# A change to a kernel

A Trainium2 kernel in raw Bass. Each change is traced through the code before it is run; then its result is given, and at the end why.

## The inputs

From the reference program:

~~~python
kernel_name = 'mk_lm_tower_d1_tok_ids768_r4_644d17'
~~~

The reference program's inputs, by name, type and shape:

~~~text
x: int32 [32, 256]
L0_tok_embedding: float32 [8000, 192]
L0_tok_pos_enc: float32 [256, 192]
L0_tok_ln_g: float32 [4, 192]
L0_tok_ln_b: float32 [4, 192]
L0_tok_Win: float32 [4, 384, 192]
L0_tok_b_in: float32 [4, 384]
L0_tok_convw: float32 [4, 192, 4]
L0_tok_convb: float32 [4, 192]
L0_tok_Wd: float32 [4, 192, 192]
L0_tok_bd: float32 [4, 192]
L0_tok_WB: float32 [4, 192, 192]
L0_tok_bB: float32 [4, 192]
L0_tok_WC: float32 [4, 192, 192]
L0_tok_bC: float32 [4, 192]
L0_tok_Wout: float32 [4, 192, 192]
L0_tok_bout: float32 [4, 192]
L0_attn_wq: float32 [192, 192]
L0_attn_bq: float32 [192]
L0_attn_wk: float32 [192, 192]
L0_attn_bk: float32 [192]
L0_attn_wv: float32 [192, 192]
L0_attn_bv: float32 [192]
L0_attn_wo: float32 [192, 192]
L0_attn_bo: float32 [192]
L0_ffn_weight_t: int8 [192, 192]
L0_ffn_bias: float32 [192]
~~~

## The kernel

This version passes the check below. Parts that the changes do not touch are left out, as marked.

~~~python
from contextlib import ExitStack
import numpy as np
import concourse.bass as bass
from concourse import mybir
F32 = mybir.dt.float32
I32 = mybir.dt.int32
U32 = mybir.dt.uint32
BF16 = mybir.dt.bfloat16
ALU = mybir.AluOpType
ACT = mybir.ActivationFunctionType
AX = mybir.AxisListType.X
P = 128
D = 192
HI, LO = 128, 64
S = 256
CT = 4
NV = 12
(V_G, V_B, V_BU, V_BV, V_W0, V_W1, V_W2, V_W3, V_CB, V_BD, V_BB, V_BC) = range(NV)
UV_H, UV_L, UV_V, UV_COLS = 0, 128, 256, 384
# ... lines 20 to 23 left out
R = 4
# ... lines 25 to 34 left out
def build(nc, tokens, embedding, pos_enc, w_uv_d, w_z_d, w_o_d, gain_d, vec_d, bout, w_qkv_d, b_qkv_d, w_out_d,
          b_out_d, w_ffn_d, b_ffn_d, rope_d, out):
    L = w_uv_d.shape[1]
# ... lines 38 to 41 left out
    FIRST, BUFFERS = 10, 4
    with ExitStack() as ctx:
# ... lines 44 to 47 left out
        def sem(name):
            return ctx.enter_context(nc.semaphore(name))
        vec = sb("vec", [P, L, 2, NV])
        gain = sb("gain", [P, L, 3, 2])
# ... lines 52 to 74 left out
        emb = rows_memory.enter_context(nc.sbuf_tensor("emb", [P, BUFFERS, CT * D], F32))
        raw_qkv = emb[:, 0:3, 0:3 * D]
        layers_memory = ctx.enter_context(ExitStack())
        def sa(name, shape, dt=F32):
            return layers_memory.enter_context(nc.sbuf_tensor(name, shape, dt))
        raw_uv = sa("raw_uv", [P, 3, UV_COLS])
        raw_z = sa("raw_z", [P, 2, Z_COLS])
        gain_rows = sa("gain_rows", [P, 2, P])
        sums = sa("sums", [P, 2, UV_COLS])
# ... lines 84 to 89 stand in the diff
        w_z_rest = sa("w_z_rest", [P, 2, 2, Z_COLS], F32R)
        ucr_h = sa("ucr_h", [P, 2, 2 * S], F32R)
        ucr_l = sa("ucr_l", [P, 2, 2 * S], F32R)
        ucr_r = sa("ucr_r", [P, 2, 2 * S], F32R)
        w_o = sa("w_o", [P, L, 2, D])
        stats = sa("stats", [P, CT, 6])
        mv = sa("mv", [P, CT, 2])
        lnt = sa("lnt", [P, 3, CT])
        rstd = sa("rstd", [P, 2, CT])
        u_h = sa("u_h", [P, 2, S + 3])
        u_l = sa("u_l", [P, S + 3])
        uc_h = sa("uc_h", [P, 2, 2, S])
        uc_l = sa("uc_l", [P, 2, S])
        sv_h = sa("sv_h", [P, 2, 2 * S])
        sv_l = sa("sv_l", [P, 2, S])
        dc_h = sa("dc_h", [P, 2, 2, S])
        dc_l = sa("dc_l", [P, 2, S])
        inp_h = sa("inp_h", [P, 2, S])
        inp_l = sa("inp_l", [P, S])
        hs_h = sa("hs_h", [P, 2, S])
        hs_l = sa("hs_l", [P, S])
        cb_l = sa("cb_l", [P, 2, S])
        hc_h = sa("hc_h", [P, 2 * S])
        hc_l = sa("hc_l", [P, S])
        ysb = sa("ysb", [P, 2, CT])
# ... lines 115 to 141 left out
        (B_UH, B_ZH, B_BH, B_BL, B_VH, B_UVL, B_ZCL, B_CH) = [banks[i // 2][:, i % 2, :] for i in range(8)]
# ... lines 143 to 157 left out
        s_first = [sem(f"s_first{k}") for k in range(FIRST)]
        s_rows = [sem(f"s_rows{k}") for k in range(2)]
        s_pos = sem("s_pos")
        s_wo = sem("s_wo")
        s_bo = [sem(f"s_bo{k}") for k in range(2)]
        s_layer = [sem(f"s_layer{l}") for l in range(L)]
        gain_spread = sem("gain_spread")
        sums_step = sem("sums_step")
        sums_ready = sem("sums_ready")
# ... lines 167 to 172 stand in the diff
        qkv_means = sem("qkv_means")
        qkv_centred = sem("qkv_centred")
        qkv_rounded = sem("qkv_rounded")
        qkv_split = sem("qkv_split")
        stats_done = sem("stats_done")
        var_ready = sem("var_ready")
        ln_step = sem("ln_step")
        rstd_ready = sem("rstd_ready")
        xs_rounded = sem("xs_rounded")
# ... lines 182 to 222 left out
        def half(b):
            return slice(b * LO, (b + 1) * LO)
# ... lines 225 to 242 left out
                            l * NCH + base - lag + 2 * j, l, base - lag + 2 * j, (base - lag) % 2), l, None)
                for m in range(l * NCH + last, (l + 1) * NCH):
                    step(lambda lag, m=m: item(m - lag), l, m - l * NCH)
            for m in range(ITEMS, ITEMS + 3):
                step(lambda lag, m=m: item(m - lag), L, m - ITEMS)
        def item(n):
            return (n, n // NCH, n % NCH, n % 2) if 0 <= n < ITEMS else None
        def first_of_layer(it):
            return isinstance(it[0], int) and it[2] == 0
# ... lines 252 to 258 stand in the diff
        def prepared(l, k, place):
            return l + 1 if k == place + (PREP_LATER if l == 0 else 0) and l + 1 < L else None
        SEQ = NT // 2
        LEAD2 = 10
        EARLY = 2
        def steps2(eng, step):
            for m in range(EARLY, LEAD2):
                step(lambda lag, m=m: m if lag is None else seq(m - lag))
            with eng.Fori(0, (SEQ - LEAD2) // 2) as j:
# ... lines 268 to 276 left out
        B_W, B_S, B_ST, B_OT, B_OT2 = (B_VH, B_UVL), (B_BH, B_BL), (B_UH, B_ZH), B_ZCL, B_CH
# ... lines 278 to 288 left out
        def _(sp):
            sp.dma_start(tok_i[:], tokens).then_inc(s_tok, 16)
            sp.dma_start(pos[:], pos_enc.rearrange("(h p) d -> p h d", p=P)).then_inc(s_pos, 16)
            sp.dma_start(gain[:], gain_d).then_inc(s_w, 16)
            sp.dma_start(vec[:], vec_d).then_inc(s_w, 16)
            def layer_loads(l):
                wait(sp, w_split, 4 * l)
                sp.dma_start(raw_uv[:], w_uv_d[:, l]).then_inc(s_layer[l], 16)
# ... lines 297 to 310 left out
            for k, (lo, hi) in enumerate(((0, P), (P, D))):
# ... lines 312 to 344 left out
        def _(pool):
# ... lines 346 to 350 left out
            def fetch(n):
# ... lines 352 to 355 left out
                for k in range(CT):
# ... lines 357 to 362 left out
                    else:
                        nc.gpsimd.indirect_dma_start(out=x[:, row * D:(row + 1) * D], out_offset=None, in_=embedding,
                                                     in_offset=of_row, compute_op=ALU.add).then_inc(s_rows[s], 16)
            for k, value in enumerate((EPS, -0.5, 1.5)):
                nc.gpsimd.memset(const[:, k, :], value).then_inc(s_zero, 1)
            def split_weights(l):
                s = l % 2
                pool.wait_ge(w_rounded, 5 * (l + 1))
                for k in range(2):
                    nc.gpsimd.tensor_tensor(w_uv_rest[:, s, k, :], raw_uv[:, k, :], w_uv[:, s, k, :].bitcast(F32),
                                            ALU.subtract).then_inc(w_split, 1)
                for k in range(2):
                    nc.gpsimd.tensor_tensor(w_z_rest[:, s, k, :], raw_z[:, k, :], w_z[:, s, k, :].bitcast(F32),
                                            ALU.subtract).then_inc(w_split, 1)
            def weight_sums(l):
                pool.wait_ge(means_done, l)
                pool.wait_ge(s_layer[l], W_LAYER)
                for j in range(2):
                    nc.gpsimd.tensor_tensor(sums[:, j, :], raw_uv[:, 0, :],
                                            gain[:, l, 0, j:j + 1].broadcast_to([P, UV_COLS]), ALU.mult
                                            ).then_inc(sums_step, 1)
                    nc.gpsimd.tensor_tensor(sums_low[:, j, :], raw_uv[0:LO, 1, :],
                                            gain[0:LO, l, 1, j:j + 1].broadcast_to([LO, UV_COLS]), ALU.mult
                                            ).then_inc(sums_step, 1)
                for j in range(2):
# ... lines 388 to 393 stand in the diff
                    return
                n, l, c, s = it
                ve, y, a = lnt[:, 0, :], lnt[:, 1, :], lnt[:, 2, :]
                wait(pool, var_ready, n + 1)
                wait(pool, xs_ready, n - 1)
                nc.gpsimd.tensor_tensor(ve, mv[:, :, 1], const[:, 0, :], ALU.add).then_inc(ln_step, 1)
                wait(pool, ln_step, LN * n + 1)
                nc.gpsimd.tensor_tensor(y, ve, const[:, 1, :], ALU.pow).then_inc(ln_step, 1)
                wait(pool, ln_step, LN * n + 2)
                nc.gpsimd.tensor_tensor(a, y, y, ALU.mult).then_inc(ln_step, 1)
                wait(pool, ln_step, LN * n + 3)
                nc.gpsimd.tensor_tensor(a, a, ve, ALU.mult).then_inc(ln_step, 1)
                wait(pool, ln_step, LN * n + 4)
                nc.gpsimd.tensor_tensor(a, a, const[:, 1, :], ALU.mult).then_inc(ln_step, 1)
                wait(pool, ln_step, LN * n + 5)
                nc.gpsimd.tensor_tensor(a, a, const[:, 2, :], ALU.add).then_inc(ln_step, 1)
                wait(pool, ln_step, LN * n + 6)
                nc.gpsimd.tensor_tensor(rstd[:, s, :], y, a, ALU.mult).then_inc(rstd_ready, 1)
            def bias_rows(it, prompt):
# ... lines 413 to 419 left out
                rows = x[:, bass.ds(c * CT * D, CT * D)].rearrange("p (k d) -> p k d", d=D)
                nc.gpsimd.tensor_tensor(rows, rows, bo_row[:, l, :][:, None, :].broadcast_to([P, CT, D]),
                                        ALU.add).then_inc(x_biased, 1)
# ... lines 423 to 430 left out
            def add_rows(n, bias, sem_):
                r = x[:, bass.ds(n * 2 * D, 2 * D)].rearrange("p (k d) -> p k d", d=D)
                nc.gpsimd.tensor_tensor(r, r, bias[:][:, None, :].broadcast_to([P, 2, D]), ALU.add).then_inc(sem_, 1)
            def inverse_deviation2(m):
# ... lines 435 to 440 left out
                nc.gpsimd.tensor_tensor(ve, mv2[:, :, 1], const[:, 0, :], ALU.add).then_inc(ln2_step, 1)
# ... lines 442 to 444 left out
                nc.gpsimd.tensor_tensor(a, y, y, ALU.mult).then_inc(ln2_step, 1)
                wait(pool, ln2_step, LN * m + 3)
                nc.gpsimd.tensor_tensor(a, a, ve, ALU.mult).then_inc(ln2_step, 1)
                wait(pool, ln2_step, LN * m + 4)
                nc.gpsimd.tensor_tensor(a, a, const[:, 1, :], ALU.mult).then_inc(ln2_step, 1)
                wait(pool, ln2_step, LN * m + 5)
                nc.gpsimd.tensor_tensor(a, a, const[:, 2, :], ALU.add).then_inc(ln2_step, 1)
                wait(pool, ln2_step, LN * m + 6)
                nc.gpsimd.tensor_tensor(rstd2[:], y, a, ALU.mult).then_inc(rstd2_ready, 1)
# ... lines 454 to 457 left out
            def round_rows2(it):
# ... lines 459 to 461 left out
                nc.gpsimd.tensor_tensor(xs1[:, s, :, 0:D], x[:, bass.ds(n * 2 * D, 2 * D)].rearrange("p (k d) -> p k d", d=D),
                                        rstd2[:, 0:2][:, :, None].broadcast_to([P, 2, D]), ALU.mult
                                        ).then_inc(xs1_rounded, 1)
            def rotate(it, t):
# ... lines 466 to 469 left out
                for i in range(2):
                    nc.gpsimd.tensor_tensor(rot[:, 0, :, i, :], w[:, :, 1 - i, :],
                                            rope[:, 1, t, i, :][:, None, :].broadcast_to([P, 2 * H, R]), ALU.mult)
                nc.gpsimd.tensor_tensor(rot[:, 1], w,
                                        rope[:, 0, t][:, None, :, :].broadcast_to([P, 2 * H, 2, R]),
                                        ALU.mult).then_inc(roped, 1)
                wait(pool, roped, 4 * n + 2 * t + 1)
                nc.gpsimd.tensor_tensor(w, rot[:, 0], rot[:, 1], ALU.add).then_inc(roped, 1)
            def low_parts(s, t):
                for o, at_ in ((0, DH), (1, 2 * DH)):
                    last = nc.gpsimd.tensor_tensor(
                        parts[:, s, t, o, :, at_:at_ + DH],
                        qk_rows[:, s, t, o * D:(o + 1) * D].rearrange("p (h d) -> p h d", d=DH),
                        parts[:, s, t, o, :, 0:DH].bitcast(F32), ALU.subtract)
# ... lines 484 to 490 left out
            def step(at, l, k):
# ... lines 492 to 500 left out
                    if k == NCH - 3:
                        bias_rows(at(1), True)
                    if k == NCH - 2:
                        bias_rows(at(1), True)
                        bias_rows(at(0), True)
                    if k == NCH - 1:
                        bias_rows(at(0), True)
                else:
                    inverse_deviation(at(-1))
# ... lines 510 to 515 stand in the diff
                    inverse_deviation2(0)
                    rounded_there(0, seq(0))
                    round_rows2(seq(0))
                    pool.wait_ge(s_w2, W2_ALL)
                elif l == L and k == 1:
                    pool.wait_ge(xn1_ready, 1)
                    add_rows(0, b_out, x1_biased)
                    inverse_deviation2(1)
                    rounded_there(1, seq(1))
# ... lines 525 to 535 left out
            def step2(at):
# ... lines 537 to 542 left out
                if it is not None:
# ... lines 544 to 546 left out
                    nc.gpsimd.tensor_tensor(
                        v_aug[:, s, :, :, 0:DH], v_rows[:, s].rearrange("p k (h d) -> p k h d", d=DH),
                        b_qkv[:, 2 * D:3 * D].rearrange("p (h d) -> p h d", d=DH)[:, None].broadcast_to([P, 2, H, DH]),
                        ALU.add).then_inc(v_placed, 1)
# ... lines 551 to 572 left out
        def _(pe):
# ... lines 574 to 578 left out
            def means(l):
                pe.wait_ge(s_layer[l], W_LAYER)
                pe.wait_ge(gain_spread, 2)
                nc.tensor.matmul(B_VH[:, 0:UV_COLS], gain_rows[:, 0, :], raw_uv[:, 0, :], start=True, stop=False)
                nc.tensor.matmul(B_VH[:, 0:UV_COLS], gain_rows[0:LO, 1, :], raw_uv[0:LO, 1, :], start=False, stop=True)
                for g in range(3):
                    c = slice(g * P, (g + 1) * P)
                    o = B_VH[:, UV_COLS + g:UV_COLS + g + 1]
                    nc.tensor.matmul(o, raw_uv[:, 0, c], gain[:, l, 0, 1:2], start=True, stop=False)
                    last = nc.tensor.matmul(o, raw_uv[0:LO, 1, c], gain[0:LO, l, 1, 1:2], start=False, stop=True)
                last.then_inc(means_done, 1)
            def means_of_sums(l):
                pe.wait_ge(mean_spread, 1)
                pe.wait_ge(sums_ready, 2 * l)
                nc.tensor.matmul(B_ZCL[:, 0:UV_COLS], gain_rows[:, 0, :], sums[:, 0, :], start=True, stop=True)
                for g in range(3):
                    last = nc.tensor.matmul(B_ZCL[:, UV_COLS + g:UV_COLS + g + 1], sums[:, 1, g * P:(g + 1) * P],
                                            ones[:, 0:1], start=True, stop=True)
                last.then_inc(means_done, 1)
            def uv_product(l, col, out):
                c, s = slice(col, col + HI), l % 2
                passes = ((w_uv[:, s, 0, c], ht[0]), (w_uv[:, s, 1, c], ht[1]), (w_uv[:, s, 2, c], ht[2]),
                          (w_uv_rest[:, s, 0, c], ht[0]), (w_uv_rest[:, s, 1, c], ht[1]))
                for k, (w, r) in enumerate(passes):
                    last = nc.tensor.matmul(out[:], w, r[:], start=(k == 0), stop=(k == len(passes) - 1))
                return last
            def z_product(l, col, b, out):
                c, s = slice(col, col + HI), l % 2
                passes = ((w_z[:, s, 0, c], ucr_h), (w_z[:, s, 1, c], ucr_l), (w_z[:, s, 0, c], ucr_r),
                          (w_z_rest[:, s, 0, c], ucr_h), (w_z_rest[:, s, 1, c], ucr_l))
                for k, (w, r) in enumerate(passes):
                    last = nc.tensor.matmul(out[:], w, r[:, b, :], start=(k == 0), stop=(k == len(passes) - 1))
                return last
            def full_passes(l, col, s, q, out, last):
                c, w_s = slice(col, col + HI), l % 2
                passes = ((w_z[:, w_s, 0, c], ucr_h), (w_z[:, w_s, 1, c], ucr_l), (w_z[:, w_s, 0, c], ucr_r),
                          (w_z_rest[:, w_s, 0, c], ucr_h))
                for k, (w, r) in enumerate(passes):
                    done = nc.tensor.matmul(out, w, r[:, s, q], start=False, stop=last and k == len(passes) - 1,
                                            skip_group_check=True)
                return done
# ... lines 620 to 623 left out
            def seq_of(bank, b):
                return bank[:, b * S:(b + 1) * S]
            def low_passes(it, part):
# ... lines 627 to 629 left out
                if part == 0:
# ... lines 631 to 633 left out
                elif part == 1:
# ... lines 635 to 641 left out
            def uv(it):
                if it is None:
                    return
                n, l, c, s = it
                if first_of_layer(it):
                    pe.wait_ge(w_split, 4 * l + 2)
                wait(pe, ht_ready, n + 1)
                wait(pe, sv_l_ready, n)
                uv_product(l, UV_L, B_UVL).then_inc(ul_done, 1)
                wait(pe, sv_ready, n)
# ... lines 652 to 658 stand in the diff
                if first_of_layer(it):
                    pe.wait_ge(w_split, 4 * (l + 1))
                wait(pe, uc_ready, n + 1)
# ... lines 662 to 670 stand in the diff
                    return
                n, l, c, s = it
                wait(pe, xs_ready, n + 1)
                wait(pe, inp_step, 2 * (n - 2))
                for g in range(3):
                    if g == 2:
                        wait(pe, hc_step, 2 * (n - 2) - 1)
                    for k in range(CT):
                        last = nc.tensor.transpose(B_T[g][:, k * P:(k + 1) * P].bitcast(F32R),
                                                   xs[:, k, g * P:(g + 1) * P], identr[:])
                last.then_inc(t_done, 1)
            def rows(it, beside):
                if it is None:
                    for part in range(3):
                        low_passes(beside, part)
# ... lines 686 to 695 left out
                def high(k):
                    return slice(k * P, (k + 1) * P)
                def low(k):
                    return slice((k % 2) * P, (k % 2 + 1) * P)
                for k in range(CT):
                    if k == 2:
                        wait(pe, dh_ready, ahead(n, 2))
                    nc.tensor.matmul(out(k, False), sv_h[:, s, high(k)], w_o[:, l, 0, :], start=(k % 2 == 0), stop=False,
                                     skip_group_check=True)
                wait(pe, hc_step, 2 * (n + 1))
                for k in range(CT):
                    nc.tensor.matmul(out(k, True), hc_h[:, high(k)], ones[:, 0:1], start=False, stop=False,
                                     skip_group_check=True)
                low_passes(beside, 0)
                for k in (0, 2, 1, 3):
                    nc.tensor.matmul(out(k, False), sv_l[half(k // 2), s, low(k)], w_o[half(k // 2), l, 1, :],
                                     start=False, stop=True, skip_group_check=True)
                low_passes(beside, 1)
                for k in (0, 2, 1, 3):
                    last = nc.tensor.matmul(out(k, True), hc_l[half(k // 2), low(k)], ones[half(k // 2), 0:1],
# ... lines 716 to 718 left out
            def b_c(it):
# ... lines 720 to 722 left out
                both = slice(0, 2 * S)
                full_passes(l, B_H, s, both, B_BH[:], True)
                full_passes(l, B_LOW[0], s, slice(0, S), B_BL[:, 0:S], False)
                full_passes(l, B_LOW[1], s, slice(S, 2 * S), B_BL[:, 0:S], True).then_inc(b_done, 1)
                full_passes(l, C_H, s, both, B_CH[:], True).then_inc(c_done, 1)
            def qkv_mean(part):
                lo, hi = QKV_COLS[part]
                pe.wait_ge(s_w2, W2_ALL)
                pe.wait_ge(mean_spread, 1)
                nc.tensor.matmul(B_ZCL[:, 0:hi - lo], gain_rows[:, 0, :], raw_qkv[:, 0, lo:hi], start=True, stop=False)
                nc.tensor.matmul(B_ZCL[:, 0:hi - lo], gain_rows[0:LO, 1, :], raw_qkv[0:LO, 1, lo:hi], start=False,
                                 stop=True).then_inc(qkv_means, 1)
            means(0)
            def rows_turned(src, dst, idn):
                for k in range(2):
                    nc.tensor.transpose(dst[:, k * P:(k + 1) * P], src[:, k, 0:HI], idn)
                for k in range(2):
                    last = nc.tensor.transpose(dst[0:LO, S + k * P:S + (k + 1) * P], src[:, k, HI:D], idn)
                return last
            def both_rows_times(turned, w, cols, dst):
# ... lines 743 to 745 left out
                for k in range(2):
                    last = nc.tensor.matmul(dst[:, k * D:(k + 1) * D], turned[0:LO, S + k * P:S + (k + 1) * P],
                                            w[0:LO, 1, cols], start=False, stop=True, skip_group_check=True)
# ... lines 749 to 760 left out
            def scores(it, g):
# ... lines 762 to 766 left out
                for t in range(2):
                    for j in range(2):
                        q = slice(HS * j, HS * j + HS)
# ... lines 770 to 772 left out
            def scores_t(m, it, g):
# ... lines 774 to 784 left out
                for t in range(2):
                    for j in range(2):
                        q = slice(HS * j, HS * j + HS)
# ... lines 788 to 790 left out
            def values(it, p):
# ... lines 792 to 798 left out
                bank, c = ((B_OT, 0), (B_OT, S), (B_OT2, 0))[p]
                for t in range(2):
                    for h in range(4):
                        last = nc.tensor.matmul(bank[32 * h:32 * h + 32, c:c + S], v_aug[:, s, t, 4 * p + h, :],
# ... lines 803 to 815 left out
            def turn_x1(it, second):
# ... lines 817 to 820 left out
                for k, (t_, g_) in enumerate(X1_PARTS[4:] if second else X1_PARTS[:4]):
# ... lines 822 to 824 left out
            def qkv_product(t_, cols, dst):
                passes = ((0, w_qkv[:, 0, cols]), (1, w_qkv[:, 1, cols]), (2, w_qkv[:, 2, cols]),
                          (0, w_qkv_rest[:, 0, cols]), (1, w_qkv_rest[:, 1, cols]))
                for k, (g_, w) in enumerate(passes):
                    last = nc.tensor.matmul(dst, h1_t[:, t_, g_, :], w, start=(k == 0), stop=(k == len(passes) - 1))
                return last
            def project_qk(it, t):
# ... lines 832 to 835 left out
                qkv_product(t, slice(0, 2 * D), B_QK[t][:, 0:2 * D]).then_inc(qk_done, 1)
            def project_v(it):
# ... lines 838 to 840 left out
                for t in range(2):
                    last = qkv_product(t, slice(2 * D, 3 * D), B_V[:, t * D:(t + 1) * D])
# ... lines 843 to 858 left out
            def project_o(it):
# ... lines 860 to 863 left out
                both_rows_times(or_t, w_out, slice(0, D), B_WO).then_inc(wo_done, 1)
# ... lines 865 to 870 left out
            def feed_forward(it):
                if it is None:
                    return
                n, s = it
                wait(pe, xt_saved, n + 1)
                both_rows_times(xq_t, w_ffn, slice(0, D), B_FF).then_inc(ff_done, 1)
            def emptied(at, lag, sem_, count, add):
                it = at(lag)
                if it is not None:
                    wait(pe, sem_, count * it[0] + add)
            def step(at, l, k):
                first = l == L and k == 2
# ... lines 883 to 889 stand in the diff
                    pe.wait_ge(sv_ready, ITEMS)
                    turn_x1(seq(0), False)
                    turn_x1(seq(0), True)
                rows(at(4), at(3))
                if first:
                    project_qk(seq(0), 0)
                b_c(at(3))
                if first:
                    project_qk(seq(0), 1)
# ... lines 899 to 905 left out
                if (to := prepared(l, k, PREP_MEANS)) is not None:
                    wait(pe, decay_ready, at(3)[0] + 1)
                    means_of_sums(to)
            steps(pe, step)
            def step2(at):
# ... lines 911 to 913 left out
                if early:
                    rows(item(ITEMS - 1), None)
# ... lines 916 to 972 left out
        def _(act):
            act.wait_ge(s_ident, 2)
            act.activation(table[:], ident[:, 0:1], ACT.Sigmoid)
            act.activation(identr[:], ident[:], ACT.Identity).then_inc(s_identr, 1)
            act.wait_ge(s_w, 32)
            act.wait_ge(s_pad, 2)
            act.wait_ge(s_nbd, 1)
            def round_weights(l):
                s = l % 2
                wait(act, c_done, (l - 1) * NCH)
                act.wait_ge(s_layer[l], W_LAYER)
# ... lines 984 to 989 stand in the diff
                return vec[:, l, part, which:which + 1]
            def save_u(it, part):
                if it is None:
                    return
                n, l, c, s = it
                if part:
                    wait(act, ul_done, n + 1)
                    wait(act, taps, 6 * n)
                    for b in range(2):
                        last = act.activation(u_l[half(b), 3:3 + S], B_UVL[0:LO, b * S:(b + 1) * S], ACT.Identity,
                                              bias=v(l, 1, V_BU)[0:LO])
                    last.then_inc(u_saved, 1)
                else:
                    wait(act, uh_done, n + 1)
                    wait(act, taps, 6 * n - 1)
                    act.activation(u_h[:, :, 3:3 + S], B_UH[:].rearrange("p (b t) -> p b t", b=2), ACT.Identity,
                                   bias=v(l, 0, V_BU)).then_inc(u_saved, 1)
            def first_tap(it, part):
# ... lines 1008 to 1010 left out
                if part:
                    wait(act, uc_ready, n - 1)
                    wait(act, inp_step, 2 * (n - 1))
                    for b in range(2):
                        last = act.activation(uc_l[half(b), s], B_UVL[0:LO, b * S:(b + 1) * S], ACT.Identity,
                                              scale=v(l, 1, V_W3)[0:LO], bias=v(l, 1, V_CB)[0:LO])
                    last.then_inc(tap_first_l, 1)
                else:
                    act.activation(uc_h[:, s], B_UH[:].rearrange("p (b t) -> p b t", b=2), ACT.Identity,
                                   scale=v(l, 0, V_W3), bias=v(l, 0, V_CB)).then_inc(tap_first_h, 1)
            def decay(it):
# ... lines 1022 to 1029 left out
                for b in range(2):
                    act.activation(dc_l[half(b), s], B_ZCL[0:LO, b * S:(b + 1) * S], ACT.Sigmoid, scale=-1.0,
                                   bias=v(l, 1, V_BD)[0:LO])
            def save_c(it):
# ... lines 1034 to 1037 left out
                for b in range(2):
                    last = act.activation(cb_l[half(b), s], B_ZCL[LO:P, b * S:(b + 1) * S], ACT.Identity,
                                          bias=v(l, 1, V_BC)[LO:P])
                last.then_inc(decay_ready, 1)
            def save_turned(it):
# ... lines 1043 to 1047 left out
                for g in range(3):
                    last = act.activation(ht[g][:], B_T[g][:], ACT.Identity)
                last.then_inc(ht_ready, 1)
            def round_rows(it):
# ... lines 1052 to 1056 left out
                for k in range(CT):
                    last = act.activation(xs[:, k, 0:D], x[:, tile_of(c, k)], ACT.Identity, scale=rstd[:, s, k:k + 1])
                last.then_inc(xs_rounded, 1)
            def round_uc(it):
# ... lines 1061 to 1065 left out
                for b in range(2):
                    last = act.activation(ucr_l[half(b), s, b * S:(b + 1) * S], uc_l[half(b), s], ACT.Identity)
                last.then_inc(uc_rounded, 1)
                wait(act, taps, 6 * n + 6)
                act.activation(ucr_h[:, s, :], uc_h[:, s].rearrange("p b t -> p (b t)"), ACT.Identity
                               ).then_inc(uc_rounded, 1)
            def gates(it):
# ... lines 1073 to 1077 left out
                for b in range(2):
                    last = act.activation(sv_l[half(b), s, :], B_UVL[LO:P, b * S:(b + 1) * S], ACT.Sigmoid,
                                          bias=v(l, 1, V_BV)[LO:P])
                last.then_inc(sv_l_ready, 1)
                act.activation(sv_h[:, s, :], B_VH[:], ACT.Sigmoid, bias=v(l, 0, V_BV)).then_inc(sv_ready, 1)
            round_weights(0)
            round_rows(item(0))
            def turned(src, dst, t_sem, n, done):
                wait(act, t_sem, n + 1)
                act.activation(dst[:, 0:S], src[:, 0:S], ACT.Identity)
                act.activation(dst[0:LO, S:2 * S], src[0:LO, S:2 * S], ACT.Identity).then_inc(done, 1)
            def save_x1(n, second):
                wait(act, t1_done, 2 * n + (2 if second else 1))
                parts_ = h1_t[:].rearrange("p t g r -> p (t g r)")
                act.activation(parts_[:, 4 * P:6 * P] if second else parts_[:, 0:4 * P],
                               B_H2[:, S:2 * S] if second else B_H1[:], ACT.Identity).then_inc(h1_ready, 1)
# ... lines 1094 to 1102 left out
            def save_heads(it, g):
# ... lines 1104 to 1108 left out
                act.activation(q_t[:, s, g, :], B_HEADS[g][:, 0:S], ACT.Identity)
                act.activation(k_t[:, s, g, :], B_HEADS[g][:, S:2 * S], ACT.Identity).then_inc(tr_saved, 1)
            def high_parts(it, t):
# ... lines 1112 to 1116 left out
                for o, at_ in ((0, (0, 2 * DH)), (1, (0, DH))):
                    for a_ in at_:
                        last = act.activation(parts[:, s, t, o, :, a_:a_ + DH],
                                              qk_rows[:, s, t, o * D:(o + 1) * D].rearrange("p (h d) -> p h d", d=DH),
                                              ACT.Identity)
                last.then_inc(hi_ready, 1)
            def save_max(it):
                if it is None:
                    return
                n, s = it
                wait(act, mt_done, n + 1)
                wait(act, mt_placed[s], 16 * (n - s))
                act.activation(mx_t[:, s, :], B_MT[0:H, 0:S], ACT.Identity, scale=-1.0).then_inc(mt_saved, 1)
            def save_o(it):
                if it is None:
                    return
                n, s = it
# ... lines 1134 to 1140 stand in the diff
                first_tap(at(2), 0)
                decay(at(3))
                save_turned(at(1))
                if l == 0 and k is not None and k <= OPENING:
                    save_c(at(3))
                    gates(at(2))
                    round_uc(at(2))
                    if k > 0:
                        round_rows(at(0))
# ... lines 1150 to 1154 left out
                if (to := prepared(l, k, PREP_ROUND)) is not None:
                    round_weights(to)
                if l == L - 1 and k == QKV_ROUND:
                    act.wait_ge(qkv_centred, 6)
                    for p in range(3):
                        act.activation(w_qkv[:, p, :], raw_qkv[:, p, :], ACT.Identity).then_inc(qkv_rounded, 1)
                if l == L and k == 0:
                    act.wait_ge(s_w2, W2_ALL)
                    act.activation(w_ffn[:, 0, :], w_ffn_words[:, 0, :].bitcast(I8), ACT.Identity)
                    act.activation(w_ffn[0:LO, 1, :], w_ffn_words[0:LO, 1, :].bitcast(I8), ACT.Identity)
                    act.activation(identb[:], ident[:], ACT.Identity).then_inc(s_identb, 1)
# ... lines 1166 to 1200 left out
        def _(dve):
# ... lines 1202 to 1206 left out
            nc.vector.tensor_scalar(tok_n[:], tok_f[:], 0.0, float(V), ALU.is_lt, ALU.mult).then_inc(s_tokstep, 1)
            dve.wait_ge(s_tokstep, 2)
            nc.vector.tensor_tensor(tok_f[:], tok_f[:], tok_n[:], ALU.add).then_inc(s_tokstep, 1)
            dve.wait_ge(s_tokstep, 3)
            nc.vector.tensor_scalar(tok_n[:], tok_f[:], 0.0, float(V - 1), ALU.max, ALU.min).then_inc(s_tokstep, 1)
            dve.wait_ge(s_tokT, 1)
            nc.vector.tensor_copy(idx[:], B_ZH[:, 0:NT]).then_inc(s_idx, 1)
            dve.wait_ge(s_w, 32)
            nc.vector.tensor_scalar(vec[:, :, :, V_BD], vec[:, :, :, V_BD], -1.0, None, ALU.mult).then_inc(s_nbd, 1)
            def v(l, part, which):
                return vec[:, l, part, which:which + 1]
            def spread_gain():
# ... lines 1219 to 1227 stand in the diff
                                                   op1=ALU.subtract).then_inc(w_centred, 1)
                whole, low, high = slice(0, P), slice(0, LO), slice(LO, P)
                for part, which, rows, g in ((0, V_BU, whole, 0), (1, V_BU, low, 1), (1, V_BV, high, 1),
                                             (0, V_BV, whole, 2)):
                    b = v(l, part, which)[rows]
                    last = nc.vector.tensor_tensor(b, b, bank[rows, UV_COLS + g:UV_COLS + g + 1], ALU.add)
                last.then_inc(w_biased, 1)
                dve.wait_ge(w_biased, 2 * l + 1)
                for part, rows in ((0, whole), (1, low)):
                    b = v(l, part, V_CB)[rows]
                    last = nc.vector.scalar_tensor_tensor(out=b, in0=v(l, part, V_BU)[rows], scalar=v(l, part, V_W3)[rows],
                                                          in1=b, op0=ALU.mult, op1=ALU.add)
                last.then_inc(w_biased, 1)
            def split_uv():
                dve.wait_ge(w_rounded, 5)
                for k in range(2):
                    nc.vector.tensor_tensor(w_uv_rest[:, 0, k, :], raw_uv[:, k, :], w_uv[:, 0, k, :].bitcast(F32),
                                            ALU.subtract).then_inc(w_split, 1)
            def split_z():
                for k in range(2):
                    nc.vector.tensor_tensor(w_z_rest[:, 0, k, :], raw_z[:, k, :], w_z[:, 0, k, :].bitcast(F32),
                                            ALU.subtract).then_inc(w_split, 1)
            def centre_qkv(part):
                lo, hi = QKV_COLS[part]
                dve.wait_ge(qkv_means, part + 1)
                for p in range(3):
                    nc.vector.tensor_tensor(raw_qkv[:, p, lo:hi], raw_qkv[:, p, lo:hi], B_ZCL[:, 0:hi - lo],
                                            ALU.subtract).then_inc(qkv_centred, 1)
            def split_qkv():
                dve.wait_ge(qkv_rounded, 3)
                for p in range(2):
                    nc.vector.tensor_tensor(w_qkv_rest[:, p, :], raw_qkv[:, p, :], w_qkv[:, p, :].bitcast(F32),
                                            ALU.subtract).then_inc(qkv_split, 1)
# ... lines 1261 to 1290 left out
            def rest_of_rows(it):
# ... lines 1292 to 1295 left out
                for k in range(CT):
                    last = nc.vector.scalar_tensor_tensor(out=xs[:, k, D:2 * D], in0=x[:, tile_of(c, k)],
                                                          scalar=rstd[:, s, k:k + 1], in1=xs[:, k, 0:D].bitcast(F32),
                                                          op0=ALU.mult, op1=ALU.subtract)
                last.then_inc(xs_ready, 1)
            def other_taps(it, ks):
# ... lines 1302 to 1304 left out
                for k in ks:
                    for part in (1, 0):
                        if k == 0:
                            wait(dve, tap_first_l if part else tap_first_h, n + 1)
                        else:
                            wait(dve, taps, 6 * n + 2 * (k - 1) + 2 - part)
                        uk = u_l[:, k:k + S] if part else u_h[:, :, k:k + S]
                        uc = uc_l[:, s] if part else uc_h[:, s]
                        nc.vector.scalar_tensor_tensor(out=uc, in0=uk, scalar=v(l, part, V_W0 + k), in1=uc,
                                                       op0=ALU.mult, op1=ALU.add).then_inc(taps, 1)
            def rest_of_uc(it, part):
# ... lines 1316 to 1318 left out
                wait(dve, uc_rounded, 2 * n + 2 - part)
                if part == 0:
                    nc.vector.tensor_tensor(ucr_r[:, s, :], uc_h[:, s].rearrange("p b t -> p (b t)"),
                                            ucr_h[:, s, :].bitcast(F32), ALU.subtract).then_inc(uc_ready, 1)
                else:
                    for b in range(2):
                        q = slice(b * S, (b + 1) * S)
                        nc.vector.tensor_tensor(ucr_l[half(1 - b), s, q], uc_l[half(b), s],
                                                ucr_l[half(b), s, q].bitcast(F32), ALU.subtract)
# ... lines 1328 to 1333 left out
            def recurrence_products(it):
# ... lines 1335 to 1338 left out
                nc.vector.scalar_tensor_tensor(out=inp_h[:], in0=B_BH[:].rearrange("p (b t) -> p b t", b=2),
                                               scalar=v(l, 0, V_BB), in1=uc_h[:, s], op0=ALU.add,
                                               op1=ALU.mult).then_inc(inp_step, 1)
                nc.vector.scalar_tensor_tensor(out=inp_l[:], in0=B_BL[:, 0:S], scalar=v(l, 1, V_BB), in1=uc_l[:, s],
                                               op0=ALU.add, op1=ALU.mult).then_inc(inp_step, 1)
            def recurrence_scan(it):
# ... lines 1345 to 1350 left out
                for b in range(2):
                    last = nc.vector.tensor_tensor_scan(out=hs_h[:, b, :], data0=dc_h[:, s, b, :], data1=inp_h[:, b, :],
                                                        initial=0.0, op0=ALU.mult, op1=ALU.add)
                last.then_inc(scan_step, 1)
            def recurrence_rest(it):
# ... lines 1356 to 1359 left out
                nc.vector.tensor_tensor_scan(out=hs_l[:], data0=dc_l[:, s], data1=inp_l[:], initial=0.0,
                                             op0=ALU.mult, op1=ALU.add).then_inc(scan_step, 1)
# ... lines 1362 to 1364 left out
                nc.vector.scalar_tensor_tensor(out=hc_h[:], in0=B_CH[:], scalar=v(l, 0, V_BC),
                                               in1=hs_h[:].rearrange("p b t -> p (b t)"), op0=ALU.add,
                                               op1=ALU.mult).then_inc(hc_step, 1)
                wait(dve, scan_step, 2 * n + 2)
                nc.vector.tensor_tensor(hc_l[:], cb_l[:, s], hs_l[:], ALU.mult).then_inc(hc_step, 1)
# ... lines 1370 to 1377 left out
            def residual(it):
# ... lines 1379 to 1383 left out
                for k in (2, 3, 0, 1):
                    xt = x[:, tile_of(c, k)]
                    last = nc.vector.scalar_tensor_tensor(out=xt, in0=B_O[k // 2][:, (k % 2) * D:(k % 2 + 1) * D],
                                                          scalar=ysb[:, s, k:k + 1], in1=xt, op0=ALU.mult, op1=ALU.add)
# ... lines 1388 to 1390 left out
            def place(n):
                dve.wait_ge(s_first[n], 16 * CT)
                rows = emb[:, n, :].rearrange("p (b d) -> p b d", b=2) if n < BUFFERS else items_of(x, n)
                nc.vector.tensor_tensor(items_of(x, n), rows, positions, ALU.add).then_inc(x_placed, 1)
# ... lines 1395 to 1402 left out
            centre_weights(0)
# ... lines 1404 to 1419 left out
            def norm_rows(m, it, k0, dst, done):
# ... lines 1421 to 1424 left out
                for k in range(2):
                    last = nc.vector.tensor_scalar(dst[:, k, :], x[:, rows_of(n, k)], mv2[:, k0 + k, 0:1],
                                                   rstd2[:, k0 + k:k0 + k + 1], ALU.subtract, ALU.mult)
                last.then_inc(done, 1)
            def rest_of_rows2(m, it):
# ... lines 1430 to 1433 left out
                for k in range(2):
                    last = nc.vector.scalar_tensor_tensor(out=xs1[:, s, k, D:2 * D], in0=x[:, rows_of(n, k)],
                                                          scalar=rstd2[:, k:k + 1], in1=xs1[:, s, k, 0:D].bitcast(F32),
                                                          op0=ALU.mult, op1=ALU.subtract)
# ... lines 1438 to 1446 left out
            def save_qk(it, t):
# ... lines 1448 to 1452 left out
                nc.vector.tensor_tensor(qk_rows[:, s, t, :], B_QK[t][:, 0:2 * D], b_qkv[:, 0:2 * D], ALU.add
# ... lines 1454 to 1461 left out
            def normalise(it, t):
# ... lines 1463 to 1470 left out
                nc.vector.tensor_tensor(o_rows[:, t, :].rearrange("p (h d) -> p h d", d=DH), o[:, :, 0:DH],
                                        o_sum[:, t, :][:, :, None].broadcast_to([P, H, DH]), ALU.mult
                                        ).then_inc(o_ready, 1)
            def add_attention(it):
# ... lines 1475 to 1480 left out
                nc.vector.tensor_tensor(r, B_WO[:, 0:2 * D], r, ALU.add).then_inc(x1_ready, 1)
            def quantise(it, k):
# ... lines 1483 to 1485 left out
                if k == 0:
                    wait(dve, xn2_ready, n + 1)
                    nc.vector.tensor_scalar(xn2[:], xn2[:], 50.0, ROUND, ALU.mult, ALU.add).then_inc(q_step, 1)
# ... lines 1489 to 1492 left out
                else:
                    wait(dve, q_step, 2 * n + 2)
                    wait(dve, xt_done, n)
                    nc.vector.tensor_scalar(xq[:], xn2[:], ROUND, None, ALU.subtract).then_inc(xq_ready, 1)
            def finish(it):
# ... lines 1498 to 1503 left out
                nc.vector.scalar_tensor_tensor(out=y_out[:, s].rearrange("p k d -> p (k d)"), in0=B_FF[:, 0:2 * D],
                                               scalar=EFF, in1=x[:, bass.ds(n * 2 * D, 2 * D)], op0=ALU.mult,
                                               op1=ALU.add).then_inc(y_ready, 1)
            def norm_early(m):
                dve.wait_ge(x_updated, ITEMS - NCH + 1)
                dve.wait_ge(var2_ready, m + 1)
                norm_statistics(seq(m), None)
                dve.wait_ge(stats2_done, m + 1)
                wait(dve, rstd2_ready, m)
                wait(dve, xn1_ready, m)
# ... lines 1514 to 1521 stand in the diff
                    if k == 0:
                        nc.vector.memset(gain_rows[:], 1.0 / D).then_inc(mean_spread, 1)
                        measure(2)
                    other_taps(at(2), (0, 1, 2))
                    save_y(at(4))
                    residual(at(4))
                    rest_of_uc(at(2), 1)
                    rest_of_uc(at(2), 0)
                    if k == OPENING:
# ... lines 1531 to 1627 left out
def kernel(**inputs):
# ... lines 1629 to 1634 left out
    def columns(m, order):
        mats = [m[k][:, :HI] if high else m[k][:, HI:] for k, high in order]
# ... lines 1637 to 1640 left out
    uv = _np.stack([uv[:HI], _np.concatenate([uv[HI:], uv[:LO]], axis=0), uv[LO:]], axis=2)
# ... lines 1642 to 1647 left out
    ln = _np.stack([ln[:HI], _np.concatenate([ln[HI:], ln[:LO]], axis=0), ln[LO:]], axis=2)
    qkv = _np.concatenate([g["L0_attn_wq"], g["L0_attn_wk"], g["L0_attn_wv"]], axis=0).T
    qkv = _np.stack([qkv[:HI], _np.concatenate([qkv[HI:], qkv[:LO]], axis=0), qkv[LO:]], axis=1)
    b_in, cw = g["L0_tok_b_in"], g["L0_tok_convw"]
    vec = _np.stack([g["L0_tok_ln_g"], g["L0_tok_ln_b"], b_in[:, :D], b_in[:, D:], cw[:, :, 0], cw[:, :, 1],
                     cw[:, :, 2], cw[:, :, 3], g["L0_tok_convb"], g["L0_tok_bd"], g["L0_tok_bB"], g["L0_tok_bC"]],
                    axis=-1).transpose(1, 0, 2)
    vec = _np.stack([vec[:HI], _np.concatenate([vec[HI:], vec[HI:]], axis=0)], axis=2)
    arrays = {
        "tokens_dram": tokens, "embedding_dram": g["L0_tok_embedding"], "pos_dram": g["L0_tok_pos_enc"],
        "w_uv_dram": uv, "w_z_dram": z, "w_o_dram": wo, "gain_dram": ln, "vec_dram": vec, "bout_dram": g["L0_tok_bout"],
# ... lines 1659 to 1671 left out
~~~

## The check

Each version is built for the chip and then run in the instruction-level simulator with its race detector on. The run must end, and the outputs must be finite and agree with the reference within bounds. A version can fail by a data race, a semaphore race, a deadlock, NaN or inf, wrong values, a read of memory that it has not written, or a refusal by the build. The simulator fills memory that was never written with NaN and refuses most reads of bytes that still belong to an earlier tile.

## Change 1, to the kernel above

~~~diff
--- before.py
+++ after.py
@@ -84,6 +84,8 @@
         sums_low = sa("sums_low", [LO, 2, UV_COLS])
         w_uv = sa("w_uv", [P, 2, 3, UV_COLS], F32R)
         w_uv_rest = sa("w_uv_rest", [P, 2, 2, UV_COLS], F32R)
+        mean_rows = sa("mean_rows", [P, UV_COLS + 3])
+        vec_new = sa("vec_new", [P, 2])
         xs = sa("xs", [P, CT, 2 * D], F32R)
         ht = [sa(f"ht_{k}", [P, 2 * S], F32R) for k in range(3)]
         w_z = sa("w_z", [P, 2, 2, Z_COLS], F32R)
@@ -167,6 +169,8 @@
         means_done = sem("means_done")
         w_centred = sem("w_centred")
         w_biased = sem("w_biased")
+        means_saved = sem("means_saved")
+        vec_step = sem("vec_step")
         w_rounded = sem("w_rounded")
         w_split = sem("w_split")
         mean_spread = sem("mean_spread")
@@ -252,7 +256,7 @@
         def ahead(n, k):
             return min(n + k, ITEMS) if isinstance(n, int) else n + k
         OPENING = 5
-        PREP_SUMS, PREP_MEANS, PREP_CENTRE, PREP_ROUND, PREP_SPLIT = 2, 3, 4, 5, 5
+        PREP_SUMS, PREP_MEANS, PREP_SAVE, PREP_CENTRE, PREP_ROUND, PREP_SPLIT = 1, 2, 3, (3, 4, 5), 5, 5
         PREP_LATER = 10
         QKV_MEANS, QKV_CENTRE, QKV_ROUND, QKV_SPLIT = (3, 4), (4, 5), 14, 15
         QKV_COLS = ((0, 2 * D), (2 * D, 3 * D))
@@ -388,6 +392,32 @@
                     pool.wait_ge(sums_step, 4 * (l - 1) + 2 * (j + 1))
                     nc.gpsimd.tensor_tensor(sums[0:LO, j, :], sums[0:LO, j, :], sums_low[:, j, :], ALU.add
                                             ).then_inc(sums_ready, 1)
+            def bias_vectors(l):
+                def v(part, which):
+                    return vec[:, l, part, which:which + 1]
+                STEPS = 7
+                done = STEPS * (l - 1)
+                pool.wait_ge(means_saved, l)
+                whole, low, high = slice(0, P), slice(0, LO), slice(LO, P)
+                for part, which, rows, g in ((0, V_BU, whole, 0), (1, V_BU, low, 1), (1, V_BV, high, 1),
+                                             (0, V_BV, whole, 2)):
+                    b = v(part, which)[rows]
+                    nc.gpsimd.tensor_tensor(b, b, mean_rows[rows, UV_COLS + g:UV_COLS + g + 1], ALU.add
+                                            ).then_inc(vec_step, 1)
+                    done += 1
+                    pool.wait_ge(vec_step, done)
+                for part, rows in ((0, whole), (1, low)):
+                    nc.gpsimd.tensor_tensor(vec_new[rows, part:part + 1], v(part, V_BU)[rows], v(part, V_W3)[rows],
+                                            ALU.mult).then_inc(vec_step, 1)
+                    done += 1
+                    pool.wait_ge(vec_step, done)
+                for part, rows in ((0, whole), (1, low)):
+                    b = v(part, V_CB)[rows]
+                    nc.gpsimd.tensor_tensor(b, b, vec_new[rows, part:part + 1], ALU.add
+                                            ).then_inc(w_biased if part else vec_step, 1)
+                    if not part:
+                        done += 1
+                        pool.wait_ge(vec_step, done)
             LN = 6
             def inverse_deviation(it):
                 if it is None:
@@ -510,6 +540,8 @@
                     bias_rows(at(0), True)
                 if (to := prepared(l, k, PREP_SUMS)) is not None:
                     weight_sums(to)
+                if (to := prepared(l, k, PREP_SAVE)) is not None:
+                    bias_vectors(to)
                 if (to := prepared(l, k, PREP_SPLIT)) is not None:
                     split_weights(to)
                 if l == L and k == 0:
@@ -652,7 +684,7 @@
                 uv_product(l, UV_V, B_VH).then_inc(uv_done, 1)
                 wait(pe, x_updated, n - 2)
                 uv_product(l, UV_H, B_UH).then_inc(uh_done, 1)
-            def z_c(it, centred):
+            def z_c(it, saved):
                 if it is None:
                     return
                 n, l, c, s = it
@@ -662,9 +694,8 @@
                 wait(pe, x_updated, n - 1)
                 z_product(l, Z_H, s, B_ZH).then_inc(zh_done, 1)
                 wait(pe, decay_ready, n)
-                if centred is not None:
-                    pe.wait_ge(w_centred, 3 * (centred + 1))
-                    pe.wait_ge(w_biased, 2 * centred + 1)
+                if saved is not None:
+                    pe.wait_ge(means_saved, saved)
                 z_product(l, Z_LC, s, B_ZCL).then_inc(z_done, 1)
             def transposes(it):
                 if it is None:
@@ -883,7 +914,7 @@
                 uv(at(2))
                 if l == L - 1 and k in QKV_CENTRE:
                     pe.wait_ge(qkv_centred, 3 * (QKV_CENTRE.index(k) + 1))
-                z_c(at(3), prepared(l, k, PREP_CENTRE))
+                z_c(at(3), prepared(l, k, PREP_SAVE))
                 transposes(at(1))
                 if first:
                     pe.wait_ge(qkv_split, 2)
@@ -984,6 +1015,7 @@
                 for k in range(2):
                     act.activation(w_z[:, s, k, :], raw_z[:, k, :], ACT.Identity).then_inc(w_rounded, 1)
                 act.wait_ge(w_centred, 3 * (l + 1))
+                act.wait_ge(w_biased, 2 + l)
                 for k in range(3):
                     act.activation(w_uv[:, s, k, :], raw_uv[:, k, :], ACT.Identity).then_inc(w_rounded, 1)
             def v(l, part, which):
@@ -1134,7 +1166,14 @@
                 wait(act, av_done, 3 * (n + 1))
                 act.activation(o_t[:, 0:2 * S], B_OT[:], ACT.Identity)
                 act.activation(o_t[:, 2 * S:3 * S], B_OT2[:, 0:S], ACT.Identity).then_inc(ot_saved, 1)
+            def save_means(l):
+                act.wait_ge(w_centred, 3 * l)
+                act.wait_ge(w_biased, 1 + l)
+                act.wait_ge(means_done, l + 1)
+                act.activation(mean_rows[:], B_ZCL[:, 0:UV_COLS + 3], ACT.Identity).then_inc(means_saved, 1)
             def step(at, l, k):
+                if (to := prepared(l, k, PREP_SAVE)) is not None:
+                    save_means(to)
                 save_u(at(2), 1)
                 first_tap(at(2), 1)
                 save_u(at(2), 0)
@@ -1219,9 +1258,14 @@
                 for k in range(2):
                     nc.vector.tensor_scalar(gain_rows[:, k, :], gain[:, 0, k, 0:1].broadcast_to([P, P]), 1.0 / D, None,
                                             ALU.mult).then_inc(gain_spread, 1)
+            def centre_part(l, k):
+                dve.wait_ge(means_saved, l)
+                nc.vector.scalar_tensor_tensor(out=raw_uv[:, k, :], in0=raw_uv[:, k, :], scalar=gain[:, l, k, 0:1],
+                                               in1=mean_rows[:, 0:UV_COLS], op0=ALU.mult,
+                                               op1=ALU.subtract).then_inc(w_centred, 1)
             def centre_weights(l):
                 dve.wait_ge(means_done, l + 1)
-                bank = B_VH if l == 0 else B_ZCL
+                bank = B_VH
                 for k in range(3):
                     nc.vector.scalar_tensor_tensor(out=raw_uv[:, k, :], in0=raw_uv[:, k, :], scalar=gain[:, l, k, 0:1],
                                                    in1=bank[:, 0:UV_COLS], op0=ALU.mult,
@@ -1514,8 +1558,9 @@
                 norm_variances(seq(m), None)
             def step(at, l, k):
                 early = l == L and k is not None
-                if (to := prepared(l, k, PREP_CENTRE)) is not None:
-                    centre_weights(to)
+                for part, place_ in enumerate(PREP_CENTRE):
+                    if (to := prepared(l, k, place_)) is not None:
+                        centre_part(to, part)
                 if l == L - 1 and k in QKV_CENTRE:
                     centre_qkv(QKV_CENTRE.index(k))
                 if l == 0 and k is not None and k <= OPENING:
~~~

### Trace

1. Hunks in order.
 - Allocations: `mean_rows` [128, 387] F32 (1548 bytes per partition) and `vec_new` [128, 2] (8 bytes).
 - Semaphores: `means_saved`, `vec_step`.
 - Constants: PREP_SUMS 2→1, PREP_MEANS 3→2, new PREP_SAVE 3, PREP_CENTRE now (3, 4, 5); ROUND and SPLIT stay 5.
 - Pool: `bias_vectors(l)`, called at PREP_SAVE; it writes `vec[:, l]` and `vec_new`.
 - PE: `z_c` waits on `means_saved` in place of `w_centred` and `w_biased`.
 - ACT: `round_weights` adds `w_biased >= 2 + l`; `save_means` copies B_ZCL[:, 0:387] at the start of a step.
 - DVE: `centre_part(l, k)`, one part per step; `centre_weights` uses B_VH only.

2. Space and operands. The sizes of the two new allocations sum to 1556 bytes per partition; the total cannot be formed from the printed lines. `save_means` is an ACT read of PSUM into SBUF in F32. `centre_part` takes `raw_uv`, `mean_rows` and a gain scalar, all SBUF from partition 0. `bias_vectors` uses SBUF operands only, and the Trainium skill's PSUM page bars GpSimd from PSUM. Its `high` rows start at 64 in both `vec` and `mean_rows`, so lanes match. Legal.

3. Schedule. For l >= 1 the steps are SUMS 1, MEANS 2, SAVE 3, CENTRE 3/4/5, ROUND and SPLIT 5. For l = 0, `place + PREP_LATER` gives 11, 12, 13, 13/14/15, 15, 15. The maximum is still 15 and the earliest step in layer 0 moves from 12 to 11. The loop body passes `None` for k, so could k = 11 fall inside a loop and skip `weight_sums(1)`? The head and `last` values of `steps` are left out, so nothing printed shows this.

4. `w_biased` counts. Layer 0's `centre_weights(0)` adds 2. Each later layer adds 1, since only part 1 of the final loop uses `w_biased if part else vec_step`. After layer l the value is 2 + l. `round_weights(0)` asks 2, `round_weights(1)` asks 3, `save_means(1)` asks 2, `save_means(2)` asks 3. All are reachable. Two engines increment this semaphore: can Pool's increment meet a wait meant for DVE's? Pool's first increment follows `means_saved >= 1`, which follows ACT's own `w_biased >= 2`, so both DVE increments are already in.

5. `vec_step` counts. Four adds, two products and one part-0 add make 7, equal to `STEPS`. Layer 1 runs 0→7 and layer 2 starts at 7 and waits 8 first. Every step is followed by its wait before the next reader. The part-1 add reads `vec_new[rows, 1]`, covered by the wait at 6. The last add increments `w_biased` with no wait of its own on Pool. Does layer 2 overwrite `vec_new` too soon? It begins behind `means_saved >= 2`, which needs `act.wait_ge(w_biased, 1 + l)` = 3. Ordered.

6. `mean_rows` reuse. `save_means(l)` overwrites what layer l-1's readers used. Its `w_centred >= 3 * l` covers all three parts of every earlier layer, and `w_biased >= 1 + l` covers Pool's readers. For l = 1 there are no earlier readers and the values 3 and 2 come from layer 0. First readers are behind `dve.wait_ge(means_saved, l)` and `pool.wait_ge(means_saved, l)`. All 387 columns are written: 384 by the first matmul of `means_of_sums`, and three single columns over 128 partitions.

7. B_ZCL. At the end of step 2 PE waits `decay_ready` to `at(3)[0] + 1`, then writes the means, ending in `means_done` = l + 1. At step 3 ACT reads the bank behind `means_done, l + 1`, and PE's next write there, `z_product(l, Z_LC, s, B_ZCL)`, waits `means_saved, saved`. The removed waits protected DVE's reads of B_ZCL; DVE no longer reads it for these layers. The new wait replaces them exactly.

8. Can ACT's early block deadlock? ACT at step 3 stands still until PE finishes step 2. PE there needs `decay_ready` for `at(3)`, given by `save_c`. `decay(at(3))` and the opening branch's `save_c(at(3))` run in the same step; the call outside the opening is left out. If it has the same lag, ACT's step 2 has already released PE. DVE's `centre_part` at step 3 then waits for ACT's first instruction of step 3, and Pool's `bias_vectors` likewise; neither is needed by `save_means(to)`, whose `w_centred` and `w_biased` counts belong to earlier layers. No printed cycle.

9. Later waits at step 5: ACT's `round_weights` needs `w_centred` 3(l+1), the third increment coming at the start of DVE's step 5, and `w_biased` from Pool's step 3. DVE reaches that start after step 4 work, which depends on ACT's step 4. Pool's `split_weights` follows ACT's rounding. The chain is forward only.

10. Earlier SUMS. Does `weight_sums(l)` at step 1 overwrite `sums` still being read? `pool.wait_ge(means_done, l)` covers `means_of_sums(l - 1)`. Its raw data comes behind `s_layer[l]`, and that load waits `w_split, 4 * l`, completed in the previous layer's preparation, so the load can proceed. `centre_part` rewrites `raw_uv` only after `means_saved`, hence after `sums_ready`, hence after Pool's reads.

11. Bias readers. `save_u`, `first_tap` and `gates` read V_BU, V_CB and V_BV on ACT. For layer l they follow ACT's own `w_biased >= 2 + l` in `round_weights(l)`, a completion of Pool's last write. DVE reads V_BB, V_BC and taps, which are other columns. Pool's reads of `vec` follow ACT's `s_w` wait through `means_saved`.

12. Arithmetic: BU and BV gain their mean columns, then CB gains the new BU times W3; centring still computes raw × gain − mean. The values equal those of the removed path.

13. Weighing: counts, buffer reuse and orderings close on printed lines. The riskiest new access is ACT's read of B_ZCL against PE's next Z_LC product; `pe.wait_ge(means_saved, saved)` closes it. What remains is unseen: the static range at k = 11, the lag of the left-out `save_c`, and the space total. The forecast is a pass.

Verdict before the run: it passes the check (chance of passing: 82 in 100).

### Result

The version failed with a data race.

~~~text
RaceCondition: Serialization hazard (Pool instruction with Q7 core 4 reading SBUF partitions 64-79 then Pool instruction with Q7 core 0 reading SBUF partitions 64-79): the earlier instruction completes at semaphore $125 >= 192 and engine Pool has only waited for $125 >= 128 when the current instruction issues; two Q7 cores both reading, or both writing, the same 16 SBUF partitions at the same time can corrupt data and hang the Pool engine (seen on trn2 hardware). Make the Pool engine wait for the earlier instruction's completion before it issues the current one.
Earlier instruction:
I-637 :  PL DMACopy out=[dt.float32@x_set+12096:[[12288, 128], [1, 192]]] in=[dt.float32@embedding_dram_set:[[192, 8000], [1, 192]], dt.int32@idx_set+63:[[64, 128], [1, 1]], R[Pool_last_index_635]] queue=qPoolDynamic mode=Copy oob_is_err=True cce_op=AluOpType.add single_packet=False ant_dge_precooked=False  update:S[s_rows1]+=16
Current instruction:
I-682 :  PL TensorTensor wait:S[vec_step]>=2 out=[dt.float32@vec_set+6183:[[96, 64], [1, 1]]] in=[dt.float32@vec_set+6183:[[96, 64], [1, 1]], dt.float32@mean_rows_set+25153:[[387, 64], [1, 1]]] op=AluOpType.add  update:S[vec_step]++1
~~~

## Trying a fix

The race line says core 4 of a Pool DMA (I-637) and core 0 of a Pool add (I-682) both read partitions 64-79; Pool had waited for 128 of the 192 that completes I-637. In I-682, `vec` offset 6183 is 64*96 + 24 + 12 + 3: row 64, layer 1, part 1, `V_BV`; `mean_rows` offset 25153 is 64*387 + 385. That is the `(1, V_BV, high, 1)` add in `bias_vectors`. Pool cores count from the operand's start partition, so `high` puts core 0 where a full-height instruction has core 4; `vec_step` orders no fetch. DVE could use `high`. On Pool, the repair must keep that mapping, or wait for the row fetches. Starting the add at partition 0 does so without a further wait; `gates` reads this column only in rows `LO:P`.

~~~diff
--- before.py
+++ after.py
@@ -399,6 +399,6 @@
                 done = STEPS * (l - 1)
                 pool.wait_ge(means_saved, l)
-                whole, low, high = slice(0, P), slice(0, LO), slice(LO, P)
-                for part, which, rows, g in ((0, V_BU, whole, 0), (1, V_BU, low, 1), (1, V_BV, high, 1),
+                whole, low = slice(0, P), slice(0, LO)
+                for part, which, rows, g in ((0, V_BU, whole, 0), (1, V_BU, low, 1), (1, V_BV, whole, 1),
                                              (0, V_BV, whole, 2)):
                     b = v(part, which)[rows]
~~~

Every operand of `bias_vectors` now starts at partition 0, so its cores keep the same partitions as the fetch. The instruction count and `STEPS` stay 7, and no allocation changes. The lower rows of part 1's `V_BV` take an extra addition from written bytes, but the printed readers do not use them. A second fault may still show at the earlier preparation steps or in the left-out lines; that weighs less than the direct cure. Chance of passing: 85 in 100.

The patched version passed the check.

The run confirms that starting the third add at partition 0 ends the race; the patched version was not run on a chip. The patch cures the fault by restoring the core mapping, with no added wait, so the order and the overlap stay. It gives up no part of the change. The add's unused lower rows are harmless by the printed readers. The count given with the fix needs a correction: `bias_vectors` issues eight instructions per layer, before and after the patch, and `STEPS` is 7 because seven of them increment `vec_step`. No other printed Pool tensor operand starts above partition 0.

## Why change 1 failed

The rule comes from the message: two Q7 cores may not both read, or both write, the same 16 partitions at the same time, so Pool has to have waited for the earlier instruction's completion. Before the change these adds ran on `nc.vector`, on no Q7 core.

The hazard is real on trn2. Harm here is unclear: the first two adds were waited on, and the Trainium skill's GPSIMD page says completion needs all eight cores, suggesting core 4 had left the DMA.

The trace in hindsight. Step 2 went wrong: "Its `high` rows start at 64 in both `vec` and `mean_rows`, so lanes match. Legal." It checked lane agreement and PSUM access, but did not ask which Q7 core serves those rows. Step 5 then checked `vec_step` only among the new instructions, and no step set the start-64 add beside Pool's earlier work. Step 13's "orderings close on printed lines" was therefore also wrong.

The printed signs were `slice(LO, P)` feeding a `nc.gpsimd.tensor_tensor`, and the indirect DMA on the same engine ending in `.then_inc(s_rows[s], 16)`. No printed wait in `bias_vectors` names `s_rows`. Pool's other waits on `s_rows` are not printed; the message supplies how far Pool had waited.

The patched version keeps the B_ZCL handover, the `w_biased` counts and the `mean_rows` reuse, and it passed, which agrees with steps 4, 6 and 7.

To carry over. When per-partition work moves from the Vector engine to Pool, check each operand's start partition: a start such as 64 gives the same rows to other Q7 cores than a start at 0 does. Then either keep the start that gives those rows to the same cores as in Pool's earlier instructions, here 0, or look for a Pool wait or an explicit Pool drain that covers the completion of every earlier Pool instruction in which another core reads the rows that this one reads, or writes the rows that it writes, indirect DMAs included.
